# Rescheduled normalisation and routing steps beside the feed-forward layers, with reordered ScalarE work in attention

A Trainium2 kernel in raw Bass, reviewed for correctness before it was run.

## The reference

~~~python
import numpy as np
import jax
import jax.numpy as jnp
def _softmax(x, axis=-1):
    return jax.nn.softmax(x, axis=axis)
def _gelu(x):
    return jax.nn.gelu(x, approximate=True)
def _silu(x):
    return jax.nn.silu(x)
def _sigmoid(x):
    return jax.nn.sigmoid(x)
def _layernorm(x, axis=-1, eps=1e-05):
    m = jnp.mean(x, axis=axis, keepdims=True)
    v = jnp.var(x, axis=axis, keepdims=True)
    return (x - m) / jnp.sqrt(v + eps)
def _scatter_add(tgt, idx, src, axis=0):
    return tgt.at[idx].add(src)
def _segment_sum(src, seg, n):
    return jax.ops.segment_sum(src, seg, n)
kernel_name = 'mk_macaron_d1_jaxref_r8_2dfe1f'
def setup_inputs(seed: int=0):
    np.random.seed(seed)
    _w = jnp.asarray
    def _L0_attn_setup():
        import jax, jax.numpy as jnp
        import numpy as np
        HEADS = 16
        DIM_HEAD = 64
        SEG = 64
        THETA = 10000.0
        NEG_INF = -1e+30
        def _rotate_half(t):
            t2 = t.reshape(*t.shape[:-1], t.shape[-1] // 2, 2)
            return jnp.stack((-t2[..., 1], t2[..., 0]), axis=-1).reshape(t.shape)
        key = jax.random.key(seed)
        ks = jax.random.split(key, 4)
        b, n, d = (2, 512, 128)
        dim_inner = HEADS * DIM_HEAD
        seq = jax.random.normal(ks[0], (b, n, d), dtype=jnp.float32)
        g_norm = jnp.ones((d,), dtype=jnp.float32)
        W_qkv = jax.random.normal(ks[1], (d, 3 * dim_inner), dtype=jnp.float32) * d ** (-0.5)
        W_out = jax.random.normal(ks[2], (dim_inner, d), dtype=jnp.float32) * dim_inner ** (-0.5)
        pm = jax.random.normal(ks[3], (2, HEADS, 16, DIM_HEAD), dtype=jnp.float32) * 0.02
        return {'seq': seq, 'g_norm': g_norm, 'W_qkv': W_qkv, 'W_out': W_out, 'pm': pm}
    _L0_attn_in = _L0_attn_setup()
    def _L0_ffn_setup():
        import jax, jax.numpy as jnp
        import numpy as np
        D_MODEL = 128
        N_EXPERTS = 8
        TOP_K = 2
        HIDDEN = 4 * D_MODEL
        key = jax.random.key(seed)
        ks = jax.random.split(key, 6)
        B, S = (2, 256)
        x = jax.random.normal(ks[0], (B, S, D_MODEL), dtype=jnp.float32)
        shared_w1 = jax.random.normal(ks[1], (HIDDEN, D_MODEL), dtype=jnp.float32) * 0.02
        shared_w2 = jax.random.normal(ks[2], (D_MODEL, HIDDEN), dtype=jnp.float32) * 0.02
        experts_w1 = jax.random.normal(ks[3], (N_EXPERTS, HIDDEN, D_MODEL), dtype=jnp.float32) * 0.02
        experts_w2 = jax.random.normal(ks[4], (N_EXPERTS, D_MODEL, HIDDEN), dtype=jnp.float32) * 0.02
        gate_w = jax.random.normal(ks[5], (N_EXPERTS, D_MODEL), dtype=jnp.float32) * 0.02
        return {'x': x, 'shared_w1': shared_w1, 'shared_w2': shared_w2, 'experts_w1': experts_w1, 'experts_w2': experts_w2, 'gate_w': gate_w}
    _L0_ffn_in = _L0_ffn_setup()
    _d = {'L0_attn_seq': _L0_attn_in['seq'], 'L0_attn_g_norm': _L0_attn_in['g_norm'], 'L0_attn_W_qkv': _L0_attn_in['W_qkv'], 'L0_attn_W_out': _L0_attn_in['W_out'], 'L0_attn_pm': _L0_attn_in['pm'], 'L0_ffn_shared_w1': _L0_ffn_in['shared_w1'], 'L0_ffn_shared_w2': _L0_ffn_in['shared_w2'], 'L0_ffn_experts_w1': _L0_ffn_in['experts_w1'], 'L0_ffn_experts_w2': _L0_ffn_in['experts_w2'], 'L0_ffn_gate_w': _L0_ffn_in['gate_w']}
    _x0 = _d['L0_attn_seq']
    _d['L0_attn_seq'] = jax.random.normal(jax.random.fold_in(jax.random.key(seed), 1), (8, 256, 128), dtype=_x0.dtype)
    del _x0
    return _d
def reference(L0_attn_seq, L0_attn_g_norm, L0_attn_W_qkv, L0_attn_W_out, L0_attn_pm, L0_ffn_shared_w1, L0_ffn_shared_w2, L0_ffn_experts_w1, L0_ffn_experts_w2, L0_ffn_gate_w):
    def _L0_attn_ref(seq, g_norm, W_qkv, W_out, pm):
        import jax, jax.numpy as jnp
        import numpy as np
        HEADS = 16
        DIM_HEAD = 64
        SEG = 64
        THETA = 10000.0
        NEG_INF = -1e+30
        def _rotate_half(t):
            t2 = t.reshape(*t.shape[:-1], t.shape[-1] // 2, 2)
            return jnp.stack((-t2[..., 1], t2[..., 0]), axis=-1).reshape(t.shape)
        b, n_tot, dim = seq.shape
        p = pm.shape[2]
        dh = DIM_HEAD
        eps = jnp.asarray(jnp.finfo(seq.dtype).eps, seq.dtype)
        x = seq * jax.lax.rsqrt(jnp.mean(seq * seq, axis=-1, keepdims=True) + eps) * g_norm
        qkv = x @ W_qkv
        q, k, v = jnp.split(qkv, 3, axis=-1)
        def split_heads(t):
            return t.reshape(b, n_tot, HEADS, dh).transpose(0, 2, 1, 3)
        q, k, v = map(split_heads, (q, k, v))
        pos = jnp.arange(n_tot, dtype=seq.dtype)
        inv_freq = 1.0 / THETA ** (jnp.arange(0, dh, 2, dtype=seq.dtype) / dh)
        ang = jnp.repeat(pos[:, None] * inv_freq, 2, axis=-1)
        cos, sin = (jnp.cos(ang), jnp.sin(ang))
        q = q * cos + _rotate_half(q) * sin
        k = k * cos + _rotate_half(k) * sin
        w = n_tot // SEG
        def seg_fold(t):
            return t.reshape(b, HEADS, w, SEG, dh).transpose(0, 2, 1, 3, 4).reshape(b * w, HEADS, SEG, dh)
        q, k, v = map(seg_fold, (q, k, v))
        pmk = jnp.broadcast_to(pm[0], (b * w, HEADS, p, dh))
        pmv = jnp.broadcast_to(pm[1], (b * w, HEADS, p, dh))
        k = jnp.concatenate((pmk, k), axis=-2)
        v = jnp.concatenate((pmv, v), axis=-2)
        scores = jnp.einsum('bhid,bhjd->bhij', q, k) * dh ** (-0.5)
        i = jnp.arange(SEG)[:, None]
        j = jnp.arange(SEG + p)[None, :]
        mask = (j < p) | (j - p <= i)
        scores = jnp.where(mask, scores, NEG_INF)
        attn = jax.nn.softmax(scores, axis=-1)
        out = jnp.einsum('bhij,bhjd->bhid', attn, v)
        out = out.transpose(0, 2, 1, 3).reshape(b * w, SEG, HEADS * dh)
        out = out @ W_out
        return out.reshape(b, n_tot, dim)
    def _L0_ffn_ref(x, shared_w1, shared_w2, experts_w1, experts_w2, gate_w):
        import jax, jax.numpy as jnp
        import numpy as np
        D_MODEL = 128
        N_EXPERTS = 8
        TOP_K = 2
        HIDDEN = 4 * D_MODEL
        B, S, D = x.shape
        T = B * S
        x_flat = x.reshape(T, D)
        shared = jnp.einsum('td,dh->th', x_flat, shared_w1.T)
        shared = jnp.einsum('th,hd->td', jax.nn.silu(shared), shared_w2.T)
        gate_logits = x_flat @ gate_w.T
        top_k_gates, top_k_idx = jax.lax.top_k(gate_logits, TOP_K)
        top_k_gates = jax.nn.softmax(top_k_gates, axis=1)
        gates = jnp.zeros((T, N_EXPERTS), dtype=x.dtype)
        gates = gates.at[jnp.arange(T)[:, None], top_k_idx].set(top_k_gates)
        h = jnp.einsum('td,ehd->teh', x_flat, experts_w1)
        expert_out = jnp.einsum('teh,edh->ted', jax.nn.silu(h), experts_w2)
        selected = jnp.einsum('ted,te->td', expert_out, gates)
        return (shared + selected).reshape(B, S, D)
    x = L0_attn_seq
    x = x + 0.5 * _L0_ffn_ref(_layernorm(x, axis=-1), L0_ffn_shared_w1, L0_ffn_shared_w2, L0_ffn_experts_w1, L0_ffn_experts_w2, L0_ffn_gate_w)
    x = x + _L0_attn_ref(_layernorm(x, axis=-1), L0_attn_g_norm, L0_attn_W_qkv, L0_attn_W_out, L0_attn_pm)
    x = x + 0.5 * _L0_ffn_ref(_layernorm(x, axis=-1), L0_ffn_shared_w1, L0_ffn_shared_w2, L0_ffn_experts_w1, L0_ffn_experts_w2, L0_ffn_gate_w)
    return x
_drawn_inputs = setup_inputs
def setup_inputs(seed=0):
    import zlib
    import numpy as np
    out = dict(_drawn_inputs(seed))
    spreads = {'L0_attn_g_norm': (1.0, 0.2)}
    factors = {'L0_attn_pm': 31.897}
    for name, (base, spread) in spreads.items():
        noise = np.random.default_rng([zlib.crc32(name.encode()), seed]).standard_normal(out[name].shape)
        drawn = base * np.exp(spread * noise) if base else spread * noise
        out[name] = jnp.asarray(drawn.astype(out[name].dtype))
    for name, factor in factors.items():
        out[name] = (out[name] * factor).astype(out[name].dtype)
    return out
~~~

## The kernel before

This version passed the check below.

Parts that the change does not touch are left out, as marked.

~~~python
from contextlib import ExitStack
import concourse.bass as bass
from concourse import mybir
F32 = mybir.dt.float32
F32R = mybir.dt.float32r
BF16 = mybir.dt.bfloat16
ALU = mybir.AluOpType
ACT = mybir.ActivationFunctionType
AX_X = mybir.AxisListType.X
P = 128
N = 512
NT = N // P
HEADS, DH, SEG, PM = 16, 64, 64, 16
HP = HEADS // 2
PAIRS = HP * NT
KEYS = P + PM
OWN = (0, P + 2 * PM)
PERSISTENT = slice(P, P + 2 * PM)
EXPERTS = 8
FE = 1 + EXPERTS
FJ = 4
FC = FE * FJ
LN_EPS = 1e-5
RMS_EPS = 2.0 ** -23
MASKED = -1e30
QK_COLS = 3 * DH
Q_AT = 2 * FE
K_AT = Q_AT + HP * QK_COLS // N
V_AT = K_AT + HP * QK_COLS // N
OUT_AT = V_AT + 2
BLOCKS = OUT_AT + 2
STAGES = 8
LAG = 3
ACT_HI, POOL_HI = (0, 3), (1, 2)
GATES_AT = 3
SR = 4
HR = 3
PR = 3
LEAD = 6
UNITS = 4 * HP
TAIL = LAG + 1
HEAD = 4
BEGUN = 6
T_LAG, AV_LAG = 2, 3
O_LAG = NT - 1 + AV_LAG
W_LAG = O_LAG + 3
ACT_NORMS = UNITS - LEAD
SLOTS = NT * (HP - 1) + W_LAG + 1
PREP = {"stats": 0, "variance": 1, "rstd": 5, "x_hat": 6, "x_hat_rest": 7, "transpose": 10, "split": 10,
        "logits": 14, "copy": 14, "compare": 15, "ties": 16, "rank": 16, "chosen": 17, "centre": 17,
        "tanh": 18, "gates": 18, "gates_t": 22, "gates_split": 22}
LATE = 34
ROWS = range(PREP["logits"])
PREP_END = PREP["gates_split"] + 1
FINISH = {"transpose": 0, "add": 0}
def macaron(nc, x_in, weights, gate_w, g_norm, pm_k, pm_v, rotary, x_out):
    groups = x_in.shape[0] - 1
    ctx = ExitStack()
    with ctx:
        def sb(name, shape, dt=F32):
            return ctx.enter_context(nc.sbuf_tensor(name, shape, dt))
        def sem(name):
            return ctx.enter_context(nc.semaphore(name))
        w_hi = sb("w_hi", [P, BLOCKS * N], F32R)
        w_lo = sb("w_lo", [P, BLOCKS * N], F32R)
        values = sb("values", [P, NT, HEADS * DH])
        k_diag = [sb(f"k_diag{i}", [P, NT, 2 * KEYS]) for i in range(2)]
        hidden = sb("hidden", [P, SR, N])
        h_hi = sb("h_hi", [P, HR, N], F32R)
        h_lo = sb("h_lo", [P, HR, N], F32R)
        scratch = sb("scratch", [P, 4 * N])
        gate_cols = [scratch[:, i * N:(i + 1) * N] for i in range(2)]
        gated = [scratch[:, (2 + i) * N:(3 + i) * N] for i in range(2)]
        q_rot = [scratch[:, i * N:(i + 1) * N] for i in range(2)]
        probs = [scratch[:, 2 * N + i * 2 * KEYS:2 * N + (i + 1) * 2 * KEYS]
                 for i in range(PR)]
        probs_t = sb("probs_t", [P, 2, 2 * P])
        pm_t = [x[0:6 * PM, 2, :] for x in (h_hi, h_lo)]
        pm_parts = sb("pm_parts", [P, 2, 6 * PM], F32R)
        norm_hi = [sb(f"norm_hi{i}", [P, N], F32R) for i in range(3)]
        norm_lo = [sb(f"norm_lo{i}", [P, N], F32R) for i in range(3)]
        gates_t = [sb(f"gates_t{i}", [DH, N], F32R) for i in range(2)]
        x1 = sb("x1", [P, NT, P])
        x2 = sb("x2", [P, NT, P])
        x3 = sb("x3", [P, NT, P])
        x_hat = sb("x_hat", [P, NT, P])
        acc = sb("acc", [P, N])
        tables = sb("tables", [P, 4, N // 2])
        ident = sb("ident", [P, P])
        ident_bf = sb("ident_bf", [P, P], BF16)
        mask_bf = sb("mask_bf", [P, 2 * KEYS], BF16)
        gate_raw = sb("gate_raw", [P, EXPERTS])
        gate_hi = sb("gate_hi", [P, EXPERTS], F32R)
        gate_lo = sb("gate_lo", [P, EXPERTS], F32R)
        pick_raw = sb("pick_raw", [DH, EXPERTS])
        pick = sb("pick", [DH, EXPERTS], F32R)
        below = sb("below", [P, EXPERTS, EXPERTS])
        above = sb("above", [P, EXPERTS, EXPERTS])
        head_rows = sb("head_rows", [P, 2])
        g_col = sb("g_col", [P, 1])
        pmk_sb = sb("pmk_sb", [P, HP, 2 * PM])
        pmv_sb = sb("pmv_sb", [96, HP, P], F32R)
        stats = sb("stats", [P, NT, 6])
        mean_vars = [sb(f"mean_var{i}", [P, NT, 2]) for i in range(2)]
        rstd = sb("rstd", [P, 2, NT])
        minus_half = sb("minus_half", [P, NT])
        logits = sb("logits", [P, NT, EXPERTS])
        top8 = sb("top8", [P, NT, EXPERTS])
        cmp_ge, cmp_gt = (x_hat[:, i:i + NT // 2, :].rearrange("p a (b e j) -> p (a b) e j", e=EXPERTS, j=EXPERTS)
                          for i in (0, NT // 2))
        rank = sb("rank", [P, NT, EXPERTS])
        top_sum = sb("top_sum", [P, NT, 1])
        centred = sb("centred", [P, NT, EXPERTS])
        tanhs = sb("tanhs", [P, NT, EXPERTS])
        gates = sb("gates", [P, NT, EXPERTS])
        neg_max = sb("neg_max", [P, 4, 2])
        row_sum = sb("row_sum", [P, 4, 2])
        row_inv = sb("row_inv", [P, 4, 2])
        warm = sb("warm", [P, 1])
        bank = [ctx.enter_context(nc.psum_tensor(f"bank{i}", [P, N], F32)) for i in range(8)]
        side = bank[7]
        v_bank = (bank[2], bank[3], bank[6])
        ld_x, ld_gate, ld_small, ld_pmv, st_out = sem("ld_x"), sem("ld_gate"), sem("ld_small"), sem("ld_pmv"), sem("st_out")
        ld_w = [sem(f"ld_w{i}") for i in range(STAGES)]
        split_hi, split_lo = sem("split_hi"), sem("split_lo")
        consts_pool, consts_act, consts_dve, pool_self = sem("consts_pool"), sem("consts_act"), sem("consts_dve"), sem("pool_self")
        hid_made, hid_silu, hid_hi_act, hid_hi_pool, hid_lo = (
            sem("hid_made"), sem("hid_silu"), sem("hid_hi_act"), sem("hid_hi_pool"), sem("hid_lo"))
        down_done, y_used, gcols_made, gcols_copied, acc_added = (
            sem("down_done"), sem("y_used"), sem("gcols_made"), sem("gcols_copied"), sem("acc_added"))
        side_made, side_used = sem("side_made"), sem("side_used")
        passed = sem("passed")
        stats_ready, rstd_ready, xhat_ready, norm_hi_ready = (
            sem("stats_ready"), sem("rstd_ready"), sem("xhat_ready"), sem("norm_hi_ready"))
        prep_self, norm_self, centred_ready, tanh_ready, gates_ready, gates_hi_ready = (
            sem("prep_self"), sem("norm_self"), sem("centred_ready"), sem("tanh_ready"), sem("gates_ready"), sem("gates_hi_ready"))
        v_made, v_copied, proj_made, rot_mul, q_ready, k_ready, k_added, rstd_self = (
            sem("v_made"), sem("v_copied"), sem("proj_made"), sem("rot_mul"), sem("q_ready"), sem("k_ready"),
            sem("k_added"), sem("rstd_self"))
        norm_done_act, parts_hi, o_raw = sem("norm_done_act"), sem("parts_hi"), sem("o_raw")
        s_made, max_ready, exp_done, inv_ready, p_ready = (
            sem("s_made"), sem("max_ready"), sem("exp_done"), sem("inv_ready"), sem("p_ready"))
        t_made, t_copied, norm_done, av_done = (
            sem("t_made"), sem("t_copied"), sem("norm_done"), sem("av_done"))
        o_hi, o_lo, wout_done, yatt_copied = sem("o_hi"), sem("o_lo"), sem("wout_done"), sem("yatt_copied")
        def w1(part, e, j):
            return part[:, 2 * e * N + j * P:2 * e * N + (j + 1) * P]
        def w2(part, e, j):
            return part[:, (2 * e + 1) * N + j * P:(2 * e + 1) * N + (j + 1) * P]
        def y_bank(e, f, role):
            odd = f % 2 if isinstance(f, int) else 1 - role // 2
            return bank[4 + (e + odd) % 2][:]
        def wait(eng, s, value):
            if not isinstance(value, int) or value > 0:
                eng.wait_ge(s, value)
        def wait_apart(eng, *waits):
            for s, v in waits:
                wait(eng, s, v)
            eng.sem_inc(passed, 1)
        def program(eng, ffn_slot, ffn, attention, prep, finish, start):
            start()
            def routing(slot):
                at = PREP["logits"] + 2 * slot
                return range(at, at + 2) if slot < 3 else range(PREP["gates_t"], PREP_END) if slot == 5 else range(0)
            prep(ROWS, role=0, n=0, r=0, m=0, src=x1, loads=1)
            def beside_lead_in(slot):
                prep(routing(slot), role=0, n=0, r=0, m=0, src=x1, loads=1)
            ffn(beside_lead_in, f=0, role=0, m=0, before=None, splits=True)
            for c in range(FC, FC + TAIL):
                ffn_slot(c, f=0, role=0)
            finish(None, role=0, m=3, count=0, g=0)
            prep(None, role=1, n=1, r=0, m=4, src=x2)
            def beside_first_attention(slot):
                prep(slot - 3, role=0, n=2, r=1, m=5, src=x1, loads=2)
            attention(a=0, m=4, beside=beside_first_attention, before=None, then=dict(f=1, role=0, m=5))
            with eng.Fori(0, groups - 1) as g:
                def beside_first_ffn(slot):
                    finish(slot - 4, role=1, m=10 * g + 8, count=g, g=g)
                    prep(slot - 7, role=2, n=3 * g + 3, r=2 * g + 2, m=10 * g + 9, src=x3)
                ffn(beside_first_ffn, f=2 * g + 1, role=0, m=10 * g + 5, before="attention", attentions=g + 1)
                def beside_second_ffn(slot):
                    finish(slot - 5, role=0, m=10 * g + 12, count=2 * g + 1, g=g)
                    prep(slot - 7, role=1, n=3 * g + 4, r=g + 1, m=10 * g + 13, src=x2)
                    prep(slot - 13, role=0, n=3 * g + 5, r=2 * g + 3, m=10 * g + 14, src=x1, loads=g + 3)
                ffn(beside_second_ffn, f=2 * g + 2, role=2, m=10 * g + 9, before=dict(f=2 * g + 1, role=0))
                def beside_attention(slot):
                    finish(slot - 4, role=2, m=10 * g + 17, count=2 * g + 2, g=g)
                attention(a=g + 1, m=10 * g + 13, beside=beside_attention, before=dict(f=2 * g + 2, role=2),
                          then=dict(f=2 * g + 3, role=0, m=10 * g + 14))
            g = groups - 1
            finish(None, role=1, m=10 * g + 8, count=g, g=g)
            prep(ROWS, role=2, n=3 * g + 3, r=2 * g + 2, m=10 * g + 9, src=x3)
            def beside_last_ffn(slot):
                prep(routing(slot), role=2, n=3 * g + 3, r=2 * g + 2, m=10 * g + 9, src=x3)
            ffn(beside_last_ffn, f=2 * g + 1, role=2, m=10 * g + 9, before=None, unused=HEAD)
            for c in range(FC, FC + TAIL):
                ffn_slot(c, f=2 * g + 1, role=2, unused=HEAD)
            finish(None, role=2, m=10 * g + 12, count=2 * g + 1, g=g)
        def steps_of(slot, schedule):
            slots = range(PREP_END) if slot is None else slot if isinstance(slot, range) else [slot]
            return [step for step, at in schedule.items() if at in slots]
        block = ctx.enter_context(nc.Block())
        @block.sync
        def _(sp):
            sp.sem_inc(st_out, 16)
            sp.dma_start(x1[:], x_in[0]).then_inc(ld_x, 16)
            sp.dma_start(gate_raw[:], gate_w).then_inc(ld_gate, 16)
            for b, blk in enumerate(split_order()):
                slot = b % (STAGES - 2)
                if b == blocks_before(1):
                    sp.dma_start(x_hat_stage(values), pm_v).then_inc(ld_pmv, 16)
                    for dst, src in ((g_col[:], g_norm), (pmk_sb[:], pm_k), (tables[:], rotary)):
                        sp.dma_start(dst, src).then_inc(ld_small, 16)
                if b >= STAGES - 2:
                    sp.wait_ge(split_lo, b - (STAGES - 2) + 1)
                sp.dma_start(stage(values, slot), weights[:, blk * N:(blk + 1) * N]).then_inc(ld_w[slot], 16)
            sp.wait_ge(side_used, 4)
            sp.dma_start(x1[:], x_in[1]).then_inc(ld_x, 16)
            with sp.Fori(0, groups - 1) as g:
                wait_apart(sp, (side_used, 10 * g + 13))
                sp.dma_start(x1[:], x_in[2:][g]).then_inc(ld_x, 16)
                wait_apart(sp, (side_used, 10 * g + 18))
                sp.dma_start(x_out[g], x3[:]).then_inc(st_out, 16)
            sp.wait_ge(side_used, 10 * (groups - 1) + 13)
            sp.dma_start(x_out[groups - 1], x3[:]).then_inc(st_out, 16)
            sp.wait_ge(st_out, 16 * (groups + 1))
            sp.wait_ge(ld_x, 16 * (groups + 1))
        @block.tensor
        def _(pe):
            def split3(out, lhs_hi, lhs_lo, rhs_hi, rhs_lo, start, stop):
                nc.tensor.matmul(out, lhs_hi, rhs_hi, start=start, stop=False)
                nc.tensor.matmul(out, lhs_hi, rhs_lo, start=False, stop=False)
                return nc.tensor.matmul(out, lhs_lo, rhs_hi, start=False, stop=stop)
            def start():
                pe.wait_ge(consts_pool, 1)
            def first_product(c, f, role, m, unused=0):
                if c == 0:
                    pe.wait_ge(side_used, m + 1)
                e, j = divmod(c, FJ)
# ... lines 240 to 242 left out
            def spread_gates(e, f, role, m, attentions):
# ... lines 244 to 248 left out
                nc.tensor.matmul(bank[6][:], pick[:, e - 1:e].broadcast_to([DH, P]),
                                 gates_t[role // 2][:], start=True, stop=True).then_inc(gcols_made, 1)
            def ffn_slot(c, f, role, m=None, begun=0, attentions=None, unused=0, splits=False):
                if splits and c < FC and c % FJ == 0:
# ... lines 253 to 265 left out
            def ffn(beside, f, role, m, before, attentions=None, unused=0, splits=False):
                for c in range(FC):
                    ffn_slot(c, f, role, m, BEGUN if before == "attention" else 0, attentions, unused, splits)
                    if isinstance(before, dict) and c < TAIL:
                        ffn_slot(FC + c, **before)
                    if beside:
                        beside(c)
            def attention(a, m, beside, before, then):
# ... lines 274 to 287 left out
                def project(w):
                    hp, j = divmod(w, 4)
                    if w >= 2:
                        pe.wait_ge(rot_mul, UNITS * a + w - 1)
                    at = (Q_AT, K_AT)[j // 2] * N + hp * QK_COLS + j % 2 * DH
                    parts = [x[:, at:at + P] for x in (w_hi, w_lo)]
                    split3(bank[w % 2][:], *parts, xh[:], xl[:], True, True).then_inc(proj_made, 1)
                def scores(s):
# ... lines 296 to 299 left out
                    if s >= 2:
                        pe.wait_ge(exp_done, 2 * (PAIRS * a + s - 1))
                    else:
                        pe.wait_ge(v_copied, 2 * NT * a + 2 * NT)
                    out = bank[2 + s % 2][:, 0:2 * KEYS]
# ... lines 305 to 342 left out
                for s in range(SLOTS):
# ... lines 344 to 355 left out
                    beside(s)
            def prep(slot, role, n, r, m, src, loads=None):
                for step in steps_of(slot, PREP):
                    if step == "transpose":
                        pe.wait_ge(xhat_ready, n + 1)
# ... lines 361 to 364 left out
                    if step == "logits" and role != 1:
# ... lines 366 to 372 left out
                        last.then_inc(side_made, 1)
                    if step == "gates_t" and role != 1:
                        pe.wait_ge(gates_ready, r + 1)
                        pe.wait_ge(side_used, m + 2)
                        for t in range(NT):
                            last = nc.tensor.transpose(side[0:EXPERTS, t * P:(t + 1) * P], gates[:, t, :], ident[:])
                        last.then_inc(side_made, 1)
            def finish(slot, role, m, count, g):
                for step in steps_of(slot, FINISH):
                    if step == "transpose":
                        if role == 1:
                            pe.wait_ge(yatt_copied, count + 1)
                        else:
                            pe.wait_ge(acc_added, EXPERTS * (count + 1))
                        pe.wait_ge(side_used, m)
                        for t in range(NT):
                            last = nc.tensor.transpose(side[:, t * P:(t + 1) * P], acc[:, t * P:(t + 1) * P], ident[:])
                        last.then_inc(side_made, 1)
            program(nc.tensor, ffn_slot, ffn, attention, prep, finish, start)
        @block.scalar
        def _(act):
# ... lines 394 to 406 left out
            def silu(c, f, role, unused=0):
                act.wait_ge(hid_made, FC * f + (BEGUN if unused else 0) + c + 1)
                wait(act, hid_lo, FC * f + c - SR + 1)
                nc.scalar.activation(hidden[:, c % SR, :], bank[c % 4][:], ACT.Silu).then_inc(hid_silu, 1)
# ... lines 411 to 413 left out
            def ffn_slot(c, f, role, begun=0, unused=0):
                if begun <= c < FC:
                    silu(c, f, role, unused)
                d = c - 1
                if (1 if begun else 0) <= d < FC and d % FJ in ACT_HI:
                    wait(act, down_done, FC * f + d - HR + 1)
                    hidden_hi(d, f, unused)
                if FJ <= c < FC and c % FJ == GATES_AT:
                    e = c // FJ
                    act.wait_ge(gcols_made, EXPERTS * f + e)
                    wait(act, y_used, FE * f + e - 1)
                    nc.scalar.activation(gate_cols[e % 2], bank[6][:], ACT.Copy).then_inc(gcols_copied, 1)
            def ffn(beside, f, role, m, before, attentions=None, unused=0, splits=False):
                for c in range(FC):
                    if splits and split_at(c) is not None:
                        split_block(split_at(c), order[split_at(c)])
                    elif splits and c == LATE:
                        act.wait_ge(ld_pmv, 16)
                        nc.scalar.activation(pmv_sb[:], x_hat_stage(values), ACT.Copy).then_inc(consts_act, 1)
                    ffn_slot(c, f, role, HEAD if before == "attention" else 0, unused)
                    if isinstance(before, dict) and c < TAIL:
                        ffn_slot(FC + c, **before)
                    if beside:
                        beside(c)
                if role == 2 or splits:
                    nc.scalar.activation(warm[:], minus_half[:, 0:1], ACT.Exp)
            def attention(a, m, beside, before, then):
                for v in range(2 * NT):
                    if before and v < TAIL:
                        ffn_slot(FC + v, **before)
                    t, half = divmod(v, 2)
                    act.wait_ge(v_made, 2 * NT * a + v + 1)
                    nc.scalar.activation(values[:, t, half * N:(half + 1) * N], v_bank[v % 3][:],
                                         ACT.Copy).then_inc(v_copied, 1)
                def exps(s):
                    act.wait_ge(max_ready, PAIRS * a + s + 1)
                    if s >= PR:
                        act.wait_ge(t_made, PAIRS * a + s - PR + 1)
                    for h in range(2):
                        nc.scalar.activation(probs[s % PR][:, h * KEYS:(h + 1) * KEYS], bank[2 + s % 2][:, h * KEYS:(h + 1) * KEYS],
                                             ACT.Exp, bias=neg_max[:, s % 4, h:h + 1],
                                             accum_out=row_sum[:, s % 4, h:h + 1]).then_inc(exp_done, 1)
                def copy_transposed(s):
                    hp, p = divmod(s, NT)
                    act.wait_ge(t_made, PAIRS * a + s + 1)
                    if s >= 2:
                        act.wait_ge(av_done, PAIRS * a + s - 1)
                    nc.scalar.activation(pm_t[hp % 2][:, p * P:(p + 1) * P], bank[4][0:6 * PM, 2 * P:3 * P], ACT.Copy)
                    nc.scalar.activation(probs_t[:, s % 2, :], bank[4][:, 0:2 * P], ACT.Copy).then_inc(t_copied, 1)
                def copy_output(hp):
                    act.wait_ge(av_done, PAIRS * a + NT * (hp + 1))
                    if hp >= 1:
                        act.wait_ge(o_lo, HP * a + hp)
                    nc.scalar.activation(acc[:], bank[5][:], ACT.Copy).then_inc(o_raw, 1)
                def normalise_second(s):
                    act.wait_ge(inv_ready, PAIRS * a + s + 1)
                    part = probs[s % PR][:, KEYS:2 * KEYS]
                    nc.scalar.activation(part, part, ACT.Copy, scale=row_inv[:, s % 4, 1:2]).then_inc(norm_done_act, 1)
                for s in range(SLOTS):
                    if s < PAIRS:
                        exps(s)
                    if 0 <= s - 1 < ACT_NORMS:
                        normalise_second(s - 1)
                    if 0 <= s - T_LAG < PAIRS:
                        copy_transposed(s - T_LAG)
                    if s >= O_LAG and (s - O_LAG) % NT == 0 and (s - O_LAG) // NT < HP:
                        copy_output((s - O_LAG) // NT)
                    if 0 <= s - PAIRS < HEAD:
                        if s == PAIRS:
                            act.wait_ge(k_ready, HP * (a + 1))
                        silu(s - PAIRS, then["f"], then["role"])
                    if s == PAIRS + HEAD:
                        act.wait_ge(wout_done, HP * a + HP - 1)
                        hidden_hi(0, then["f"])
                    beside(s)
                act.wait_ge(wout_done, HP * (a + 1))
                nc.scalar.activation(acc[:], bank[6][:], ACT.Copy).then_inc(yatt_copied, 1)
            def prep(slot, role, n, r, m, src, loads=None):
                for step in steps_of(slot, PREP):
                    if step == "split":
                        act.wait_ge(side_made, m + 1)
                        scale = g_col[:, 0:1] if role == 1 else 1.0
                        nc.scalar.activation(norm_hi[role][:], side[:], ACT.Copy, scale=scale).then_inc(norm_hi_ready, 1)
                    if step == "tanh" and role != 1:
                        act.wait_ge(centred_ready, r + 1)
                        nc.scalar.activation(tanhs[:], centred[:], ACT.Tanh).then_inc(tanh_ready, 1)
                    if step == "gates_split" and role != 1:
                        act.wait_ge(side_made, m + 3)
                        nc.scalar.activation(gates_t[role // 2][0:EXPERTS, :], side[0:EXPERTS, :],
                                             ACT.Copy).then_inc(gates_hi_ready, 1)
            def finish(slot, role, m, count, g):
                pass
            program(nc.scalar, ffn_slot, ffn, attention, prep, finish, start)
        @block.vector
        def _(dve):
            order = split_order()
            def split_block(b, blk):
                slot = b % (STAGES - 2)
                dve.wait_ge(split_hi, b + 1)
                cols = slice(blk * N, (blk + 1) * N)
                nc.vector.tensor_tensor(w_lo[:, cols], stage(values, slot), w_hi[:, cols].bitcast(F32),
                                        ALU.subtract).then_inc(split_lo, 1)
            def start():
                for i in range(2):
                    nc.vector.memset(gates_t[i][:].bitcast(F32), 0.0)
                    nc.vector.memset(k_diag[i][:], 0.0)
            def split_gate():
                dve.wait_ge(consts_act, 1)
                nc.vector.tensor_tensor(gate_lo[:], gate_raw[:], gate_hi[:].bitcast(F32), ALU.subtract).then_inc(consts_dve, 1)
                dve.wait_ge(consts_pool, 3)
                dve.wait_ge(ld_small, 16 * 3)
            def split_persistent():
                dve.wait_ge(consts_act, 2)
                low = slice(4 * PM, 6 * PM)
                nc.vector.tensor_tensor(pmv_sb[low], x_hat_stage(values)[low], pmv_sb[low].bitcast(F32),
                                        ALU.subtract).then_inc(consts_dve, 1)
            def use_output(e, f, role):
                dve.wait_ge(down_done, FC * f + FJ * (e + 1))
                y = y_bank(e, f, role)
                if e == 0:
                    nc.vector.tensor_scalar(acc[:], y, 0.5, None, ALU.mult).then_inc(y_used, 1)
                else:
                    dve.wait_ge(gcols_copied, EXPERTS * f + e)
                    if e >= 3:
                        dve.wait_ge(acc_added, EXPERTS * f + e - 2)
                    nc.vector.tensor_tensor(gated[e % 2], y, gate_cols[e % 2], ALU.mult).then_inc(y_used, 1)
            def ffn_slot(c, f, role, unused=0):
                if c < FC:
                    dve.wait_ge(hid_silu, FC * f + unused + c + 1)
                    halves = FC // 2 * f + FJ // 2 * (c // FJ)
                    if c % FJ in ACT_HI:
                        extra = 1 if unused else 0
                        dve.wait_ge(hid_hi_act, halves + ACT_HI.index(c % FJ) + 1 + extra)
                    else:
                        dve.wait_ge(hid_hi_pool, halves + POOL_HI.index(c % FJ) + 1)
                    wait(dve, down_done, FC * f + c - HR + 1)
# ... lines 550 to 568 left out
            def attention(a, m, beside, before, then):
# ... lines 570 to 587 left out
                def normalise(s):
                    dve.wait_ge(inv_ready, PAIRS * a + s + 1)
                    for h in range(1 if s < ACT_NORMS else 2):
                        part = probs[s % PR][:, h * KEYS:(h + 1) * KEYS]
                        last = nc.vector.tensor_scalar(part, part, row_inv[:, s % 4, h:h + 1], None, ALU.mult)
                    last.then_inc(norm_done, 1)
                def persistent_parts(s):
                    return (probs[s % PR][:, PERSISTENT],
                            pm_parts[:, s % 2, :].rearrange("p (i k) -> p i k", i=3))
                def persistent_hi(s):
                    raw, parts = persistent_parts(s)
                    dve.wait_ge(norm_done, PAIRS * a + s + 1)
                    dve.wait_ge(norm_done_act, ACT_NORMS * a + min(s + 1, ACT_NORMS))
                    if s >= 2:
                        dve.wait_ge(t_made, PAIRS * a + s - 1)
# ... lines 603 to 615 left out
                for s in range(SLOTS):
                    if s < PAIRS:
                        find_max(s)
                    if ACT_NORMS <= s - 1 < PAIRS:
                        invert_sums(s - 1)
                    if 0 <= s - 1 < PAIRS:
# ... lines 622 to 624 left out
                    if 0 <= s - 1 < PAIRS:
                        persistent_hi(s - 1)
                    if s < ACT_NORMS:
                        invert_sums(s)
                    if 0 <= s - 1 < PAIRS:
# ... lines 630 to 633 left out
            LINKS = 5
            def prep(slot, role, n, r, m, src, loads=None):
                for step in steps_of(slot, PREP):
                    if step == "stats":
                        if role == 0:
                            dve.wait_ge(ld_x, 16 * loads)
                        else:
                            dve.wait_ge(side_used, m)
                        for t in range(NT):
                            last = nc.vector.bn_stats(stats[:, t, :], src[:, t, :])
                        last.then_inc(norm_self, 1)
                    if step == "variance":
# ... lines 646 to 649 left out
                    if step in ("x_hat", "x_hat_rest"):
                        if step == "x_hat":
                            dve.wait_ge(rstd_ready, n + 1)
                        for t in range(NT // 2) if step == "x_hat" else range(NT // 2, NT):
                            last = nc.vector.tensor_scalar(x_hat[:, t, :], src[:, t, :], mean_vars[role % 2][:, t, 0:1],
                                                           rstd[:, 1, t:t + 1], ALU.subtract, ALU.mult)
                        if step == "x_hat_rest":
                            last.then_inc(xhat_ready, 1)
                    if step == "split":
                        dve.wait_ge(norm_hi_ready, n + 1)
                        high = norm_hi[role][:].bitcast(F32)
                        if role == 1:
                            nc.vector.scalar_tensor_tensor(norm_lo[role][:], side[:], g_col[:, 0:1], high,
                                                           ALU.mult, ALU.subtract).then_inc(side_used, 1)
                        else:
                            nc.vector.tensor_tensor(norm_lo[role][:], side[:], high, ALU.subtract).then_inc(side_used, 1)
                    if role == 1:
# ... lines 667 to 693 left out
                    if step == "centre":
                        nc.vector.scalar_tensor_tensor(centred[:], top_sum[:].broadcast_to([P, NT, EXPERTS]), -0.5,
                                                       logits[:], ALU.mult, ALU.add).then_inc(centred_ready, 1)
                    if step == "gates":
                        dve.wait_ge(tanh_ready, r + 1)
                        nc.vector.scalar_tensor_tensor(gates[:], tanhs[:], 1.0, rank[:], ALU.add,
                                                       ALU.mult).then_inc(gates_ready, 1)
                    if step == "gates_split":
                        dve.wait_ge(gates_hi_ready, r + 1)
                        part = gates_t[role // 2]
                        nc.vector.tensor_tensor(part[32:32 + EXPERTS, :], side[0:EXPERTS, :],
                                                part[0:EXPERTS, :].bitcast(F32), ALU.subtract).then_inc(side_used, 1)
            def finish(slot, role, m, count, g):
                for step in steps_of(slot, FINISH):
                    if step == "add":
                        dve.wait_ge(side_made, m + 1)
                        old, new = ((x1, x2), (x2, x3), (x3, x3))[role]
                        if role == 1:
                            wait(dve, st_out, 16 * g + 16)
                        nc.vector.tensor_tensor(new[:], side[:].rearrange("p (t d) -> p t d", t=NT), old[:],
                                                ALU.add).then_inc(side_used, 1)
            program(nc.vector, ffn_slot, ffn, attention, prep, finish, start)
        @block.gpsimd
        def _(pool):
# ... lines 718 to 733 left out
            def later_constants():
# ... lines 735 to 741 left out
                link(nc.gpsimd.affine_select(out=ident_bf[:], in_=ident_bf[:], compare_op=ALU.not_equal, fill=1.0,
                                             base=0, pattern=[[-1, P]], channel_multiplier=1))
                for at in OWN:
                    own = mask_bf[:, at:at + P]
                    link(nc.gpsimd.affine_select(out=own, in_=own, compare_op=ALU.is_ge, fill=MASKED, base=0,
                                                 pattern=[[-1, P]], channel_multiplier=1))
                    link(nc.gpsimd.memset(mask_bf[SEG:P, at:at + SEG], MASKED))
                for quarter, (first, second) in enumerate(((1.0, 0.0), (0.0, 1.0), (1.0, 0.0), (0.0, 1.0))):
                    rows = slice(quarter * 32, (quarter + 1) * 32)
# ... lines 751 to 778 left out
            def attention(a, m, beside, before, then):
# ... lines 780 to 812 left out
                for s in range(SLOTS):
# ... lines 814 to 817 left out
                    beside(s)
            def prep(slot, role, n, r, m, src, loads=None):
                for step in steps_of(slot, PREP):
                    if step == "rstd":
                        wait_apart(pool, (stats_ready, n + 1))
                        factor, term = (1 + RMS_EPS, LN_EPS * RMS_EPS) if role == 1 else (1.0, LN_EPS)
                        nc.gpsimd.tensor_scalar(rstd[:, 0, :], mean_vars[role % 2][:, :, 1], factor, term,
                                                ALU.mult, ALU.add).then_inc(rstd_self, 1)
                        wait_apart(pool, (rstd_self, n + 1))
                        nc.gpsimd.tensor_tensor(rstd[:, 1, :], rstd[:, 0, :], minus_half[:], ALU.pow).then_inc(rstd_ready, 1)
            def finish(slot, role, m, count, g):
                pass
            program(nc.gpsimd, ffn_slot, ffn, attention, prep, finish, start)
def stage(values, slot):
    return values[:, slot // 2, slot % 2 * N:(slot % 2 + 1) * N]
def x_hat_stage(values):
    return values[0:96, NT - 1, :].rearrange("p (h d) -> p h d", h=HP)
def blocks_before(experts):
    rest = BLOCKS - Q_AT
    experts = min(experts, FE)
    return 2 * experts + (rest * (experts - 1) + FE - 2) // (FE - 1)
def split_at(c):
    b = blocks_before((c + 1) // FJ + 1) + (c + 1) % FJ
    return b if b < blocks_before((c + 1) // FJ + 2) else None
def split_order():
    order = []
    for e in range(FE):
        order += [2 * e, 2 * e + 1]
        while len(order) < blocks_before(e + 1):
            order.append(Q_AT + len(order) - 2 * (e + 1))
    return order
def kernel(L0_attn_seq, L0_attn_g_norm, L0_attn_W_qkv, L0_attn_W_out, L0_attn_pm,
           L0_ffn_shared_w1, L0_ffn_shared_w2, L0_ffn_experts_w1, L0_ffn_experts_w2, L0_ffn_gate_w):
# ... lines 851 to 888 left out
    for name, a in ins.items():
        arrays[name] = np.ascontiguousarray(a)
        args.append(nc.dram_tensor(name, a.shape, mb.dt.from_np(a.dtype), kind="ExternalInput").ap())
    args.append(nc.dram_tensor("out", shape, mb.dt.float32, kind="ExternalOutput").ap())
    macaron(nc, *args)
    r = run_bass_kernel_spmd(nc, [arrays], core_ids=[0])
    out = np.asarray(r.results[0]["out"])
    return out.transpose(0, 2, 1, 3).reshape(b, s, d)
~~~

## The change

The routing chain gets more slack: tanh, the gates and the gate transpose each move two slots later in `PREP`. `routing` and the second FFN's offset for the next group's preparation are adjusted so that the chain still ends in slot 35 of 36. In attention, ScalarE normalises the previous pair's second head before the exponentials of the next pair, so that VectorE's `persistent_hi` can start sooner.

~~~diff
--- before.py
+++ after.py
@@ -47,9 +47,9 @@
 ACT_NORMS = UNITS - LEAD
 SLOTS = NT * (HP - 1) + W_LAG + 1
 PREP = {"stats": 0, "variance": 1, "rstd": 5, "x_hat": 6, "x_hat_rest": 7, "transpose": 10, "split": 10,
         "logits": 14, "copy": 14, "compare": 15, "ties": 16, "rank": 16, "chosen": 17, "centre": 17,
-        "tanh": 18, "gates": 18, "gates_t": 22, "gates_split": 22}
+        "tanh": 20, "gates": 20, "gates_t": 24, "gates_split": 24}
 LATE = 34
 ROWS = range(PREP["logits"])
 PREP_END = PREP["gates_split"] + 1
 FINISH = {"transpose": 0, "add": 0}
@@ -160,9 +160,9 @@
         def program(eng, ffn_slot, ffn, attention, prep, finish, start):
             start()
             def routing(slot):
                 at = PREP["logits"] + 2 * slot
-                return range(at, at + 2) if slot < 3 else range(PREP["gates_t"], PREP_END) if slot == 5 else range(0)
+                return range(at, at + 2) if slot < 4 else range(PREP["gates_t"], PREP_END) if slot == 5 else range(0)
             prep(ROWS, role=0, n=0, r=0, m=0, src=x1, loads=1)
             def beside_lead_in(slot):
                 prep(routing(slot), role=0, n=0, r=0, m=0, src=x1, loads=1)
             ffn(beside_lead_in, f=0, role=0, m=0, before=None, splits=True)
@@ -180,9 +180,9 @@
                 ffn(beside_first_ffn, f=2 * g + 1, role=0, m=10 * g + 5, before="attention", attentions=g + 1)
                 def beside_second_ffn(slot):
                     finish(slot - 5, role=0, m=10 * g + 12, count=2 * g + 1, g=g)
                     prep(slot - 7, role=1, n=3 * g + 4, r=g + 1, m=10 * g + 13, src=x2)
-                    prep(slot - 13, role=0, n=3 * g + 5, r=2 * g + 3, m=10 * g + 14, src=x1, loads=g + 3)
+                    prep(slot - 11, role=0, n=3 * g + 5, r=2 * g + 3, m=10 * g + 14, src=x1, loads=g + 3)
                 ffn(beside_second_ffn, f=2 * g + 2, role=2, m=10 * g + 9, before=dict(f=2 * g + 1, role=0))
                 def beside_attention(slot):
                     finish(slot - 4, role=2, m=10 * g + 17, count=2 * g + 2, g=g)
                 attention(a=g + 1, m=10 * g + 13, beside=beside_attention, before=dict(f=2 * g + 2, role=2),
@@ -469,12 +469,12 @@
                     act.wait_ge(inv_ready, PAIRS * a + s + 1)
                     part = probs[s % PR][:, KEYS:2 * KEYS]
                     nc.scalar.activation(part, part, ACT.Copy, scale=row_inv[:, s % 4, 1:2]).then_inc(norm_done_act, 1)
                 for s in range(SLOTS):
+                    if 0 <= s - 1 < ACT_NORMS:
+                        normalise_second(s - 1)
                     if s < PAIRS:
                         exps(s)
-                    if 0 <= s - 1 < ACT_NORMS:
-                        normalise_second(s - 1)
                     if 0 <= s - T_LAG < PAIRS:
                         copy_transposed(s - T_LAG)
                     if s >= O_LAG and (s - O_LAG) % NT == 0 and (s - O_LAG) // NT < HP:
                         copy_output((s - O_LAG) // NT)
~~~

## The check

The check is the build for the chip, then a run in the instruction-level simulator with its race detector on. The run must end, and the outputs must be finite and agree with the reference within bounds. The ways it can end:

A. it passes
B. a data race: two accesses to the same memory (SBUF, PSUM or DRAM) that nothing orders, a PSUM bank conflict among them
C. a semaphore race: a wait that different increments can meet, or an increment or clear that is not ordered with a wait and can change what the wait sees
D. deadlock or hang: instructions wait on each other for ever, whether the build finds the cycle, the simulator stops, or the run times out
E. NaN or inf turns up in an output or on the way
F. wrong values: finite, but they differ from the reference by more than the check allows
G. a read of memory that was never written or still holds another tile's data, or an access out of bounds
H. the build refuses the kernel: no space, an operand or instruction that the hardware rules do not allow, or a check of the builder such as low-precision accumulation
I. the chip stops the program with an error

## The review, before the run

**Coverage of the schedule.** `PREP_END` becomes 25.
- `routing` covers steps 14–21 in slots 0–3 and step 24 in slot 5. Steps 22 and 23 are empty, so nothing is skipped.
- Beside the first FFN, role 2 ends at 7+24 = 31. Beside the second FFN, role 0 ends at 11+24 = 35. In the first attention it ends at 3+24 = 27 of 38 slots. All fit.

**ScalarE reorder.** `normalise_second(s - 1)` waits for `inv_ready` from `invert_sums(s - 1)`, which is in VectorE slot s-1 for s-1 < 26. `exps(s)` waits for `find_max(s)`, which is later on the same engine. The moved wait is therefore the weaker one, and no cycle appears. The two calls touch different `probs` slots. The dependence of `normalise_second` on `exps(s - 1)` still goes through `exp_done` and `inv_ready`. Safe.

**`x_hat`, second FFN.** Role 1's transpose and split are in slot 17, and role 0 now writes `x_hat` in slot 17. VectorE runs role 1's prep first, and its split waits for `norm_hi_ready`, which follows the PE transposes. Safe, with no slack.

**`side`.** Role 1 uses count 10g+13 in slot 17. Role 0 uses 10g+14 to 10g+16 in slots 21, 25 and 35. The order is kept.

**`x1`.** Stats in slot 11 still wait for `ld_x`, and that load follows the add in slot 5. An earlier slot can only stall longer.

**`mean_vars`, `norm_hi`, `gates_t`.** `mean_vars` is double-buffered by role. The others are protected by PE order and `side_made`. Safe.

**`stats`.** Role 0 overwrites it in slot 11, after role 1 read it in slot 8. Both are on VectorE, so program order covers this reuse.

**`rstd`, the place that deserves the least trust.** There is one buffer for all roles. GpSimd writes `rstd[:, 1, :]`; VectorE reads it in `x_hat` and `x_hat_rest`. GpSimd's guard before overwriting it is `wait_apart(pool, (stats_ready, n + 1))`.

With offset 13, the second FFN ran as follows:
- Role 1 read `rstd` in slots 13 and 14.
- Role 0's `variance` was also in slot 14, and role 1's prep is called first there.
- So `stats_ready` for role 0 rose only after the last read of role 1's `rstd`. The guard covered the reuse.

With offset 11:
- Role 0's `variance` is in VectorE slot 12, before role 1's `x_hat` (13) and `x_hat_rest` (14).
- GpSimd writes role 0's `rstd` in slot 16. Its `stats_ready` wait can be met while role 1's values are still to be read. `rstd_self` is GpSimd's own semaphore and says nothing about VectorE.

Other waits could order it by accident.
- GpSimd's last high-half copy before slot 16 is presumably product 14. By the pattern of the other engines it waits for `hid_silu` and for 12 `down_done` counts, which reach VectorE's low half of product 11 (slot 11). That is too early.
- The gated add of expert 2 presumably waits for `y_used`. If `use_output` runs at `c - LAG`, that is VectorE slot 14 before `beside(14)`. Then `x_hat` is covered, but the two reads of `x_hat_rest` (t = 2, 3) are not.
- If `use_output` runs at `c - TAIL`, it is in slot 15 and covers both. Those lines are not shown. `TAIL = LAG + 1` fits VectorE at `LAG` and GpSimd one slot later, but also both at `TAIL`.

In simulated time the reads probably finish first, so the values would stay right. The fault would then be an unordered write after read on `rstd`, reported by the race detector.

**Semaphore counts.** `stats_ready`, `norm_self` and `rstd_ready` still rise in order of n, from one engine each. No dtype, shape or allocation changes, and no new uninitialised read appears.

Chances: A 0.36, B 0.56, C 0.02, D 0.03, E 0.005, F 0.015, G 0.005, H 0.004, I 0.001.

Forecast: B.

## The result

The version failed with a data race.

~~~text
RaceCondition: Single-core race (core 0)
WRITE(stats) without proper synchronization with prior op READ(stats) which is DVE instruction #448, but this WRITE is only synchronized with DVE instructions through #447.
Prior Instruction I-6397 : DVE BNStatsAggregate out=[dt.float32@mean_var1_set:[[8, 128], [1, 2]]] in=[dt.float32@stats_set:[[24, 128], [1, 6]]] 
Current Instruction I-6433 : DVE BNStats wait:S[ld_x]>=R[DVE_tmp_6430] out=[dt.float32@stats_set:[[24, 128], [1, 6]]] in=[dt.float32@x1_set:[[512, 128], [1, 128]]] 
~~~

## The repair

A later version passed the same check. Against the failing version:

~~~diff
--- before.py
+++ after.py
@@ -633,18 +633,19 @@
                     beside(s)
             LINKS = 5
             def prep(slot, role, n, r, m, src, loads=None):
                 for step in steps_of(slot, PREP):
                     if step == "stats":
                         if role == 0:
                             dve.wait_ge(ld_x, 16 * loads)
                         else:
                             dve.wait_ge(side_used, m)
+                        wait(dve, stats_ready, n)
                         for t in range(NT):
                             last = nc.vector.bn_stats(stats[:, t, :], src[:, t, :])
                         last.then_inc(norm_self, 1)
                     if step == "variance":
                         wait_apart(dve, (norm_self, n + 1))
                         for t in range(NT):
                             last = nc.vector.bn_aggr(mean_vars[role % 2][:, t, :], stats[:, t, :])
                         last.then_inc(stats_ready, 1)
                     if step in ("x_hat", "x_hat_rest"):
@@ -813,19 +814,19 @@
                 for s in range(SLOTS):
                     if s >= O_LAG and (s - O_LAG) % NT == 0 and (s - O_LAG) // NT < HP:
                         output_hi((s - O_LAG) // NT)
                     if s + LEAD < UNITS:
                         add_products(s + LEAD)
                     beside(s)
             def prep(slot, role, n, r, m, src, loads=None):
                 for step in steps_of(slot, PREP):
                     if step == "rstd":
-                        wait_apart(pool, (stats_ready, n + 1))
+                        wait_apart(pool, (stats_ready, n + 1), (xhat_ready, n))
                         factor, term = (1 + RMS_EPS, LN_EPS * RMS_EPS) if role == 1 else (1.0, LN_EPS)
                         nc.gpsimd.tensor_scalar(rstd[:, 0, :], mean_vars[role % 2][:, :, 1], factor, term,
                                                 ALU.mult, ALU.add).then_inc(rstd_self, 1)
                         wait_apart(pool, (rstd_self, n + 1))
                         nc.gpsimd.tensor_tensor(rstd[:, 1, :], rstd[:, 0, :], minus_half[:], ALU.pow).then_inc(rstd_ready, 1)
             def finish(slot, role, m, count, g):
                 pass
             program(nc.gpsimd, ffn_slot, ffn, attention, prep, finish, start)
 def stage(values, slot):
~~~

## Which parts matter

Each of these was run through the same check:

- only the part of the repair at lines 642 to 642 (from `for t in range(NT):`) of the failing version: failed with a data race ("RaceCondition: Single-core race (core 0) / WRITE(rstd) without proper synchronization with prior op READ(rstd) which is DVE instruction #470, but this WRITE is only synchronized with DVE instructions through #469. / Prior Instruction I-6482 : DVE TensorScalarPtr out=[dt.float32@x_hat_set+256:[[512, 128], [1, 128]]] in=[dt.float32@x2_set+256:[[512, 128], [1, 128]], dt.float32@mean_var1_set+4:[[8, 128], [1, 1]], dt.float32@rstd_set+6:[[8, 128], [1, 1]]] op0=AluOpType.subtract reverse0=False op1=AluOpType.mult reverse1=False apply_transpose=False is_tensor_")
- only the part of the repair at lines 822 to 822 (from `wait_apart(pool, (stats_ready, n + 1))`) of the failing version: failed with a data race, as before

## Why

**The fault.** One edit causes it: `prep(slot - 11, role=0, n=3 * g + 5, ...)` in `beside_second_ffn`, where 13 stood before. It exposed two unordered reuses of single buffers shared by role 1 and role 0. The check reported `stats` first and `rstd` once that was repaired.

**`stats`.**
- The prior access writes `mean_var1` and reads `stats` at offset 0, so it is role 1's first `bn_aggr` (t = 0). With offset 7 and `"variance": 1` it stands in VectorE slot 8.
- The current access is a `BNStats` on `x1` with an `ld_x` wait whose value is in a register. That is role 0's first `bn_stats` in the loop, now in slot 11.

With offset 13, `bn_stats` came in slot 13 after role 1's `x_hat`, whose prep is called first. That step runs `dve.wait_ge(rstd_ready, n + 1)`. GpSimd raises `rstd_ready` only after its wait on `stats_ready`, which the last `bn_aggr` increments. So VectorE had met a semaphore chain covering its own reads. In slot 11 that wait still lies two slots ahead.

Of the printed waits that remain, none reaches further than `FC * f + c - HR + 1` on `down_done`. At c = 11 it asks for nine products, the last being product 8. If TensorE waits on `hid_lo` there (lines left out), this covers VectorE through the low half of product 8, in slot 8 just before the aggregation. That fits "through #447" against #448.

**`rstd`.** With only the `stats` wait added, the check reports `rstd_set+6`, `x_hat_set+256` and `mean_var1_set+4`. That is role 1's `x_hat_rest` at t = 2, in slot 14. The current instruction is cut off in the message; the only writes to `rstd` in the printed code are GpSimd's in the `rstd` step, for role 0 in slot 16.

GpSimd's guard was `wait_apart(pool, (stats_ready, n + 1))`. With offset 13, role 0's `variance` followed role 1's `x_hat_rest` within slot 14, so the guard covered the reads. With offset 11 it is raised in slot 12, before the reads in slots 13 and 14.

The numbers agree. Take one low-half instruction per slot, and expert outputs used at `c - LAG` (slots 10 and 14):

| Instructions | Numbers |
|---|---|
| `bn_aggr`, role 1 | 448–451 |
| slots 9 and 10 | 452–454 |
| slot 11, with `bn_stats` | 455–459 |
| slot 12, with `bn_aggr` | 460–464 |
| slot 13, with `x_hat` | 465–467 |
| slot 14 before `x_hat_rest` | 468–469 |
| `x_hat_rest`, t = 2 | 470 |

So #469 would be the gated product of expert 2. This rests on lines left out, and on the added wait taking no number, since #448 and #470 come from two versions.

**The repair.** Both waits are needed.
- `wait(dve, stats_ready, n)` makes `bn_stats` wait until all n earlier aggregations are complete. The increments come from earlier VectorE instructions, so it cannot deadlock. Alone it removes the first report and the `rstd` race appears.
- `(xhat_ready, n)` makes GpSimd wait until all n earlier preparations have finished reading `rstd`. Alone it leaves the first report as it was.

The `xhat_ready` wait cures a true hazard between engines. The `stats_ready` wait states an order on one in-order engine; the runs do not show whether it changes any value.

The `PREP` shifts, `routing` and the ScalarE reorder stay unchanged in the passing version, so they need no repair. Returning the offset to 13 and leaving the rest is not run; it would put role 0's last step in slot 37 of 36.

**Not settled.** No run shows a wrong value from either race.

## On a chip

The `rstd` reuse could do harm: nothing orders GpSimd's overwrite after VectorE's `x_hat_rest` reads, so a late VectorE would normalise with the other role's scale and give finite wrong values without an error; this rests on the code, and no run shows how likely it is. For `stats`, the Trainium skill's page "VectorE: DVE Perf Modes" measures stale same-engine reads between consecutive instructions, but here an early read is overwritten several slots later on an in-order engine, so probably only the checker objects; that is an inference.

## The review in hindsight

The letter was right, and so was the named place. The step that decided it was comparing `variance` of role 0 (slot 12) with `x_hat` and `x_hat_rest` of role 1 (slots 13 and 14). It even named the case in which only the `x_hat_rest` reads stay uncovered. The part run confirms exactly that, at t = 2.

The flaw is that the first report was on a buffer the review closed: "Both are on VectorE, so program order covers this reuse." That was assumed. The checker did not take program order on VectorE as enough here for a later write over an earlier read.

The code gave a hint. `wait_apart(dve, (norm_self, n + 1))` makes VectorE wait on its own `bn_stats`, so the author did not rely on program order there, although that case is a read after a write. Asking of `stats` what was asked of `rstd`, namely which wait ordered it with offset 13, leads to `dve.wait_ge(rstd_ready, n + 1)` in slot 13. The new slot 11 comes before that wait.

Of the remark that "the reads probably finish first" in simulated time, the order fits the part run's message, which names the read at t = 2 as the prior access of the write; that the values would stay right was not tested by any run.

## What to carry to other kernels

When a change moves one stage of a pipeline earlier against another, list every single-buffered tile that the two stages share and find the wait that ordered its reuse before; an order that came only from the relative slots may be lost. Do this for tiles written and read on one engine too, because this race detector asked for a semaphore between a VectorE read and a later VectorE write of `stats`. After one race is repaired, expect another from the same move: here each wait alone still failed.
